# A change to a kernel

A Trainium2 kernel in raw Bass. Each change is traced through the code before it is run; then its result is given, and at the end why.

## The inputs

The reference program's inputs, by name, type and shape:

~~~text
x: float32 [12500, 64]
src: int32 [200000]
dst: int32 [200000]
edge_attr_32: float32 [200000, 32]
edge_type_8: int32 [200000]
edge_weight1: float32 [200000, 1]
L0_gnn_W1n: float32 [64, 128]
L0_gnn_b1n: float32 [128]
L0_gnn_W2n: float32 [128, 64]
L0_gnn_b2n: float32 [64]
L0_gnn_W1e: float32 [32, 64]
L0_gnn_b1e: float32 [64]
L0_gnn_W2e: float32 [64, 64]
L0_gnn_b2e: float32 [64]
L0_gnn_res_w: float32 [1]
L0_gnn_dp_scale: float32 [1]
L0_gnn_gamma: float32 [64]
L0_gnn_beta: float32 [64]
L1_gnn_weight: float32 [4, 64, 64]
L1_gnn_w_comp: float32 [8, 4]
L1_gnn_h_bias: float32 [64]
~~~

## The kernel

This version passes the check below. Parts that the changes do not touch are left out, as marked.

~~~python
import concourse.bass as bass
from concourse import mybir
from contextlib import ExitStack
def kernel_body(
    nc: bass.Bass,
    x: bass.AP,
    src: bass.AP,
    dst: bass.AP,
    edge_attr: bass.AP,
    edge_type: bass.AP,
    edge_weight: bass.AP,
    W1n: bass.AP,
# ... lines 13 to 27 left out
):
# ... lines 29 to 34 left out
    P = 128
    N, F = x.shape
    E, DE = edge_attr.shape
    R, B = w_comp.shape
# ... lines 39 to 41 left out
    NB = -(-N // P)
# ... lines 43 to 45 left out
    J = 4
    ST = P * J
    FULL = E // ST
    TAIL_P = (E - FULL * ST) // J
    assert TAIL_P * J == E - FULL * ST and 0 < TAIL_P < P
    TAIL_ROWS = [min(P, max(0, E - FULL * ST - j * P)) for j in range(J)]
    TAIL_FULL = TAIL_ROWS.count(P)
    TAIL_REST = TAIL_ROWS[TAIL_FULL]
    assert TAIL_REST and not any(TAIL_ROWS[TAIL_FULL + 1 :]) and P == J * DE
    BODY = 10
    BODIES = FULL // BODY
    assert FULL == BODY * BODIES
    TILES = FULL + 1
    V = 2
    HALF = BODY // V
    TURN = 2 * HALF
    LAST = FULL // V
    LOOPS = LAST // TURN
    assert LAST * V == FULL and LAST == LOOPS * TURN + HALF and BODIES == 2 * LOOPS + 1
    CH, REST = 5, 3
    CHUNKS = (NB - REST) // CH + 1
    assert CH * (CHUNKS - 1) + REST == NB and REST <= CH and CH * F <= 512
    EARLY = 3
    RC = FULL // P
    R_REST = FULL - RC * P
# ... lines 71 to 77 left out
    with ctx:
# ... lines 79 to 82 left out
        def sem(name):
            return ctx.enter_context(nc.semaphore(name))
# ... lines 85 to 89 left out
        onehot_x = work[:, 0 : J * P].rearrange("p (j n) -> p j n", j=J)
        at_w = J * P
        msg = work[:, at_w : at_w + 2 * V * J * F].rearrange("p (r q f) -> p r q f", r=2, f=F)
        at_w += 2 * V * J * F
        onehot = work[:, at_w : at_w + 2 * V * J * P].rearrange("p (r q n) -> p r q n", r=2, n=P)
# ... lines 95 to 104 left out
        RCH = RC + 2
# ... lines 106 to 113 left out
        rows = sb("rows", [P, BODY, J, F])
# ... lines 115 to 150 left out
        b2e_3 = sb("b2e_3", [3, V * J * F], bf16)
# ... lines 152 to 164 left out
        RECORD, LAST_RECORD = 4 * HALF, 4 * LAST
        control = sb("control", [1, 4 * (LAST + 1)], i32)
# ... lines 167 to 169 left out
        chunk_ends = work[0:1, at_w : at_w + CHUNKS - 1]
        at_w += CHUNKS - 1
        is_below = work[0:1, at_w : at_w + BODIES * (CHUNKS - 1)].rearrange("o (i c) -> o i c", c=CHUNKS - 1)
# ... lines 173 to 176 left out
        ps_T = pb("ps_T", [P, 512])
        ps_z = pb("ps_z", [P, 512])
        ps_o = [pb(f"ps_o{k}", [P, 512]) for k in range(2)]
        ps_agg0 = pb("ps_agg0", [P, 512])
        ps_agg1 = pb("ps_agg1", [P, 512])
# ... lines 182 to 191 stand in the diff
        node_psT = [ps_T, ps_agg0]
        list_banks = [ps_o[0], ps_o[1], ps_z, ps_fin]
        s_hidden_const = sem("s_hidden_const")
# ... lines 195 to 211 left out
        x_turned = sem("x_turned")
# ... lines 213 to 234 left out
        s_out = sem("s_out")
        attr_loaded = [sem(f"attr_loaded{h}") for h in range(2)]
        first_loaded = sem("first_loaded")
# ... lines 238 to 264 stand in the diff
        normed = [sem(f"normed{l}") for l in range(2)]
        fin_read = [sem(f"fin_read{l}") for l in range(2)]
        block_copied = [sem(f"block_copied{l}") for l in range(2)]
        block_turned = [sem(f"block_turned{l}") for l in range(2)]
        chunk_zeroed = sem("chunk_zeroed")
        block = ctx.enter_context(nc.Block())
        MSG_LEAD, HID_LEAD, MM1_LEAD = 3, 1, 1
        MM2_LEAD, SUM_LEAD, ADD_LEAD = 1, 2, [2, 3]
        def is_fixed(p):
            return isinstance(p, int)
        def pairs_of(halves):
            if is_fixed(halves) and halves >= BODIES:
                return LAST - HALF + EARLY if halves == BODIES else LAST + 1
            return halves * HALF
        def blocks_in(c):
            return REST if is_fixed(c) else CH
        def record_of(p, u, i):
            return LAST_RECORD if is_fixed(p) and p == LAST else i * (2 * RECORD) + u // HALF % 2 * RECORD
        def further_first(p, u, i):
            at = record_of(p, u, i) + (3 if is_fixed(p) and p == LAST else 3 * HALF + u % HALF)
            return control[0:1, at : at + 1] if is_fixed(at) else control[0:1, bass.ds(at, 1)]
        def width(p):
            return 1 if is_fixed(p) and p == LAST else V
        def next_chunk(engine, done, limit, k, work_on):
            engine.reg_load(limit, final[0:1, bass.ds(k, 1)])
            with engine.If(engine.snap(done) < engine.snap(limit)):
                work_on(engine.snap(done, min_val=0, max_val=CHUNKS - 2))
                engine.reg_add(done, done, 1)
        def part_of_chunk(engine, done, limit, k, part, work_on):
            engine.reg_load(limit, final[0:1, bass.ds(k, 1)])
            with engine.If(engine.snap(done) < engine.snap(limit)):
                work_on(engine.snap(done, min_val=0, max_val=CHUNKS - 2), PARTS[part])
                if part == len(PARTS) - 1:
                    engine.reg_add(done, done, 1)
        def remaining_chunks(engine, done, limit, work_on):
            engine.reg_load(limit, final[0:1, BODIES + 1 : BODIES + 2])
            with engine.While(lambda: engine.snap(done) < engine.snap(limit)):
                work_on(engine.snap(done, min_val=0, max_val=CHUNKS - 2))
                engine.reg_add(done, done, 1)
            work_on(CHUNKS - 1)
# ... lines 305 to 340 left out
        NORM_AFTER = 1
        PARTS = ((0, 2), (2, 4), (4, CH))
        PART_AFTER = (2, 3, 4)
# ... lines 344 to 350 stand in the diff
            sp.dma_start(x_sb[:, 0:FIRST, :], x_main[:, 0:FIRST, :]).then_inc(s_x_first, 16)
            sp.wait_ge(s_zero, 4)
            for o, a in HIDDEN_CONSTS:
# ... lines 354 to 368 left out
            def load_attr(h, g):
                sp.dma_start(
                    attr[:, h, :, :].rearrange("p u (t q) -> p (u t) q", t=V), attr_groups[g]
# ... lines 372 to 375 left out
            rel_main = (CHUNKS - 1) * CH * P * R
            rel_chunks = rel_table[0:rel_main].rearrange("(c b p r) f -> c p b (r f)", b=CH, p=P, r=R)
            rel_last = rel_table[rel_main:].rearrange("(b p r) f -> p b (r f)", p=P, r=R)
            out_chunks = out[0 : (CHUNKS - 1) * CH * P, :].rearrange("(c b p) f -> c p b f", b=CH, p=P)
            def store_rel(c):
                parts = [(b, b + 1) for b in range(REST)] if is_fixed(c) else [(0, CH)]
                for lo, hi in parts:
                    sp.wait_ge(rel_staged, c * CH + hi)
                    sp.sem_inc(loads_begun, 1)
                    table = rel_last if is_fixed(c) else rel_chunks[c]
# ... lines 386 to 396 left out
            def layer0_loads():
                sp.reg_mov(done, 0)
                with sp.Fori(0, LOOPS - 1) as i:
                    for h in range(2):
                        sp.wait_ge(attr_turned, i * TURN + (h + 1) * HALF)
                        load_attr(h, i * 2 + (2 + h))
                        next_chunk(sp, done, limit, i * 2 + h, store_rel)
                sp.wait_ge(attr_turned, (BODIES - 2) * HALF)
                load_attr(0, BODIES - 1)
                next_chunk(sp, done, limit, BODIES - 3, store_rel)
                sp.wait_ge(attr_turned, (BODIES - 1) * HALF)
                load_attr_tail()
                next_chunk(sp, done, limit, BODIES - 2, store_rel)
            def layer1_stores():
                sp.reg_mov(done, 0)
                with sp.Fori(0, BODIES - 1) as i:
                    sp.wait_ge(added[1][1], i * HALF + (HALF + ADD_LEAD[1]))
                    next_chunk(sp, done, limit, i + 1, store_out)
            for o, a in SCALE_CONSTS:
                sp.dma_start(o, a).then_inc(s_scale_const, 16)
            for o, a in EDGE_CONSTS:
                sp.dma_start(o, a).then_inc(s_edge_const, 16)
            sp.dma_start(first_i, src_begin).then_inc(first_loaded, 16)
# ... lines 420 to 424 left out
            for q in range(V * J):
# ... lines 426 to 438 left out
            sp.wait_ge(s_out, 16 * (CHUNKS + 1))
        @block.gpsimd
        def _(pool):
# ... lines 442 to 486 left out
            def gather(l, t):
# ... lines 488 to 490 left out
                else:
                    lists = src_ix if t < BODY else src_turned
                if l == 0 and t == 0:
                    pool.wait_ge(first_taken, 1)
# ... lines 495 to 508 stand in the diff
                if l == 1:
                    pool.wait_ge(row_taken, 4)
# ... lines 511 to 513 left out
        def _(act):
# ... lines 515 to 540 left out
            nc.scalar.copy(
                src_ix[:, :, :], ps_fin[:, 0 : J * BODY].rearrange("p (j t) -> p t j", j=J)
# ... lines 543 to 546 left out
            lead = act.alloc_register("act_lead")
            def count(p):
                return lead
            def edge_lower(p):
                act.wait_ge(mm1_done, p + 1 + MM1_LEAD if is_fixed(p) else count(p))
                nc.scalar.activation(
                    low_pair, ps_z[:, :], ACT.Identity, bias=b1e_low[:], scale=SLOPE
                ).then_inc(low_ready, 1)
            def step(p):
                if not is_fixed(p):
                    edge_lower(p)
                    act.reg_add(lead, lead, 1)
                    return
                if p + 2 <= LAST:
                    edge_lower(p + 2)
            def stage_weights(k, h, n):
                nc.scalar.copy(
                    ps_o[h][:, 0 : n * J],
                    enorm[:, bass.ds(k * BODY, n), :].rearrange("p t j -> p (t j)"),
                ).then_inc(weights_staged, 1)
            copied, rooted, limit = (act.alloc_register(f"act_{n}") for n in ("copied", "rooted", "limit"))
            tabled = act.alloc_register("act_tabled")
            def root(count, n):
                act.wait_ge(var_ready, count)
                of_blocks = var[:, 0:n]
                nc.scalar.activation(of_blocks, of_blocks, ACT.Sqrt, bias=eps_c[:], scale=1.0 / F).then_inc(std_ready, 1)
            def copy_blocks(l, c, halves):
                if isinstance(c, int):
                    return
                act.wait_ge(half_done[l], halves)
                act.wait_ge(added[l][1], pairs_of(halves) + ADD_LEAD[1])
                act.wait_ge(block_turned[l], c * CH + 1)
                nc.scalar.copy(to_turn, acc[:, 0, bass.ds(c * (CH * P), CH * P)]).then_inc(block_copied[l], 1)
            def copy0(c, halves):
                copy_blocks(0, c, halves)
                if isinstance(c, int):
                    act.wait_ge(block_turned[0], c * CH + (REST + 1))
                else:
                    act.wait_ge(block_copied[0], c + 1)
                act.sem_inc(root_tables, 1)
                n = (REST + 1 if is_fixed(c) else CH) * P
                nc.scalar.copy(
                    acc[:, 0, bass.ds(c * (CH * P), n)], zero_c[:].to_broadcast([P, n])
# ... lines 590 to 593 left out
            def finish1(c, halves):
                copy_blocks(1, c, halves)
                root(c + (2 * CHUNKS + 1), blocks_in(c))
            def rel_copies(c, part=None):
                lo, hi = part or (0, blocks_in(c))
                if lo == 0:
# ... lines 600 to 603 left out
                    act.sem_inc(copies_begun, 1)
                def turned(b):
                    act.wait_ge(x_turned, c * CH + (b + 1))
                    nc.scalar.copy(xT[:, b % 2, :], ps_xT[0:F, :]).then_inc(xT_ready, 1)
                turned(lo)
                for b in range(lo, hi):
# ... lines 610 to 612 left out
                    nc.scalar.copy(rel_rows[:, b, :], ps_rel[b % 2][:, :]).then_inc(rel_staged, 1)
# ... lines 614 to 618 left out
            for n, o in ((SRC, src_turned), (WEIGHT, enorm)):
                for c, bank in enumerate(list_banks):
                    act.wait_ge(list_turned, n * 4 + c + 1)
                    t = min(P, FULL - c * P)
                    turned = bank[:, :].rearrange("p (j t) -> p t j", j=J)
                    nc.scalar.copy(o[:, c * P : c * P + t, :], turned[:, 0:t, :]).then_inc(list_taken, 1)
                for j, p in ((slice(0, TAIL_FULL), P), (slice(TAIL_FULL, TAIL_FULL + 1), TAIL_REST)):
                    nc.scalar.copy(o[0:p, FULL, j], turned[0:p, t, j]).then_inc(list_taken, 1)
            act.reg_mov(tabled, 0)
            act.reg_mov(copied, 0)
            act.reg_mov(rooted, 0)
            act.wait_ge(s_control, 1)
            act.sem_inc(mm1_done, MM1_LEAD)
            edge_lower(0)
            edge_lower(1)
            def half_of_layer0(k, pairs):
                for u, p in enumerate(pairs):
                    step(p)
                    if u == NORM_AFTER:
                        next_chunk(act, rooted, limit, k, roots0)
                    if u in PART_AFTER:
                        part_of_chunk(act, tabled, limit, k, PART_AFTER.index(u), rel_copies)
            act.reg_mov(lead, 4)
            with act.Fori(0, LOOPS) as i:
                for h in range(2):
                    half_of_layer0(i * 2 + h, [i * TURN + (h * HALF + u) for u in range(HALF)])
                    next_chunk(act, copied, limit, i * 2 + (h + 1), lambda c: copy0(c, i * 2 + (h + 1)))
            first = LAST - HALF
            step(first)
            next_chunk(act, rooted, limit, BODIES - 1, roots0)
            step(first + 1)
            next_chunk(act, tabled, limit, BODIES - 1, rel_copies)
            step(first + 2)
            next_chunk(act, copied, limit, BODIES, lambda c: copy0(c, BODIES))
            next_chunk(act, rooted, limit, BODIES, roots0)
            step(first + 3)
# ... lines 655 to 666 stand in the diff
            with act.Fori(0, LOOPS - 1) as i:
                for h in range(2):
                    half_of_layer1(i, h)
            for h in range(2):
                half_of_layer1(LOOPS - 1, h)
            next_chunk(act, copied, limit, BODIES, lambda c: finish1(c, BODIES))
            remaining_chunks(act, copied, limit, lambda c: finish1(c, BODIES + 1))
        @block.vector
        def _(dve):
            steps = [0]
            def link(ins):
                steps[0] += 1
                ins.then_inc(s_dve, 1)
# ... lines 680 to 690 left out
            def node_store(q, k):
                dve.wait_ge(node_mm2, q + 1)
                nc.vector.tensor_tensor(
                    xt_all[:, bass.ds(q * 2, 2), :],
                    ps_o[k][:, 0 : 2 * F].rearrange("p (b f) -> p b f", b=2),
                    b2n_r[:].rearrange("p (o f) -> p o f", o=1).to_broadcast([P, 2, F]),
                    ALU.add,
                ).then_inc(node_out, 1)
            def take_part(t):
                link(nc.vector.tensor_copy(b2e_parts[:, t, :], (b2e_res if t else b2e_f)[:]))
                if t == 2:
                    dve.sem_inc(s_b2e, 1)
# ... lines 703 to 713 left out
            def rel_add(b):
                link(nc.vector.tensor_tensor(rel_w[:], rel_w[:], rel_terms, ALU.add))
                if b == B - 1:
                    dve.sem_inc(rel_w_ready, 1)
# ... lines 718 to 775 left out
            for c, bank in enumerate(list_banks):
# ... lines 777 to 780 left out
                if n == P:
                    dve.sem_inc(rel_taken, 1)
            for j, p in ((slice(0, TAIL_FULL), P), (slice(TAIL_FULL, TAIL_FULL + 1), TAIL_REST)):
                link(relative(rel[0:p, FULL : FULL + 1, j], turned[0:p, n : n + 1, j], FULL, 1))
            dve.sem_inc(rel_taken, 1)
# ... lines 786 to 792 left out
            step = 1
# ... lines 794 to 808 left out
            dve.sem_inc(s_control, 1)
            def row_of(o, sources, types):
                return nc.vector.scalar_tensor_tensor(o, sources, float(R), types, ALU.mult, ALU.add)
            for c, bank in enumerate(list_banks):
# ... lines 813 to 815 left out
                tiles = slice(c * P, c * P + n)
                turned = bank[:, :].rearrange("p (j t) -> p t j", j=J)
                link(row_of(row_ix[:, tiles, :], src_turned[:, tiles, :], turned[:, 0:n, :]))
                if n == P:
                    dve.sem_inc(row_taken, 1)
            for j, p in ((slice(0, TAIL_FULL), P), (slice(TAIL_FULL, TAIL_FULL + 1), TAIL_REST)):
                link(row_of(row_ix[0:p, FULL, j], src_turned[0:p, FULL, j], turned[0:p, n, j]))
            dve.sem_inc(row_taken, 1)
            window = [[dve.alloc_register(f"dve_window{u}{t}") for t in range(V)] for u in range(HALF)]
            further = [dve.alloc_register(f"dve_further{u}") for u in range(HALF)]
            x_done, shift, left, lead, landed, staged = (
                dve.alloc_register(f"dve_{n}") for n in ("x_done", "shift", "left", "lead", "landed", "staged")
            )
            def count(p, ahead, offset):
                return p + 1 + ahead + offset if is_fixed(p) else lead
            def spans_of_half(i, h):
                at = i * (2 * RECORD) + h * RECORD
                n = 3 * HALF
                dve.reg_load(
                    further + [window[u][t] for t in range(V) for u in range(HALF)],
                    control[0:1, at : at + n] if is_fixed(at) else control[0:1, bass.ds(at, n)],
# ... lines 837 to 839 left out
            def one_hot(o, r, q):
                return nc.vector.tensor_tensor(
                    o,
                    iota_ps.rearrange("p (o n) -> p o n", o=1).to_broadcast([P, q, P]),
                    r.rearrange("p (j o) -> p j o", o=1).to_broadcast([P, q, P]),
                    ALU.is_equal,
                )
            def add_window(first, bank, at):
                for g in range(2):
                    f = slice(g * F, (g + 1) * F)
                    a = acc[f, 0, bass.ds(first, P)]
                    last = nc.vector.tensor_tensor(a, a, bank[f, at + g * P : at + (g + 1) * P], ALU.add)
                return last
# ... lines 853 to 860 stand in the diff
                    dve.reg_load(left, further_first(p, u, i))
                    dve.wait_ge(added[l][1], p + (1 + ADD_LEAD[1]))
                    dve.reg_sub(further[r], further[r], left)
                    for t in range(width(p)):
                        if t:
                            dve.reg_mov(left, further[r])
                        with dve.While(lambda: dve.snap(left) > 0):
                            dve.reg_add(x_done, x_done, 1)
                            moved = rel[:, TILES, :]
                            k = dve.snap(left, min_val=1, max_val=NB)
                            one = rel_pairs[:, bass.ds(p, 1), t * J : (t + 1) * J].rearrange("p o j -> p (o j)")
                            nc.vector.tensor_scalar(
                                moved, one, shifts[:, bass.ds(k, 1)], None, ALU.subtract
                            ).then_inc(rel_moved[l], 1)
                            dve.wait_ge(rel_moved[l], dve.snap(x_done))
                            one_hot(onehot_x, moved, J).then_inc(x_onehot_ready[l], 1)
                            dve.wait_ge(x_scattered[l], dve.snap(x_done))
                            dve.reg_mul(shift, left, P)
                            dve.reg_add(shift, shift, window[r][t])
                            add_window(dve.snap(shift, min_val=0, max_val=NB * P), ps_x, 0).then_inc(x_added[l], 1)
                            dve.wait_ge(x_added[l], dve.snap(x_done))
                            dve.reg_sub(left, left, 1)
                    dve.reg_mov(further[r], 0)
            def main_one_hot(p, r):
                q = width(p) * J
                of_pair = rel_pairs[:, bass.ds(p, 1), 0:q].rearrange("p o j -> p (o j)")
                one_hot(onehot[:, r, 0:q, :], of_pair, q)
            def edge_hidden(p):
                dve.wait_ge(low_ready, count(p, 0, 0))
                nc.vector.scalar_tensor_tensor(
                    hid_pair, ps_z[:, :], b1e_c[:], low_pair, ALU.add, ALU.max
                ).then_inc(hid_ready, 1)
            def attr_turn(p, u, turns):
# ... lines 894 to 931 stand in the diff
            def over_features(ap, n):
                return ap[:, 0:n].rearrange("p (b o) -> p b o", o=1).to_broadcast([P, n, F])
            def over_blocks(ap, n):
# ... lines 935 to 945 stand in the diff
                link_c(nc.vector.tensor_reduce(mean[:, 0:n], values, axis=AX.X, op=ALU.add))
                link_c(nc.vector.scalar_tensor_tensor(
                    apart, over_features(mean, n), -1.0 / F, values, ALU.mult, ALU.add))
                link_c(nc.vector.tensor_tensor(squared, apart, apart, ALU.mult))
                nc.vector.tensor_reduce(var[:, 0:n], squared, axis=AX.X, op=ALU.add).then_inc(var_ready, 1)
                if scaled:
                    link_c(nc.vector.tensor_tensor(apart, apart, over_blocks(gamma_r[:], n), ALU.mult))
                dve.wait_ge(std_ready, count)
                link_c(nc.vector.reciprocal(inv_std[:, 0:n], var[:, 0:n]))
                if kept is not None:
                    dve.wait_ge(x_turned, kept * CH)
                    dve.sem_inc(norms_begun, 1)
                    dve.wait_ge(x_kept, kept)
                    dve.sem_inc(norms_begun, 1)
                return nc.vector.tensor_tensor(target, apart, over_features(inv_std, n), ALU.mult)
            def finish0(c):
                link_c, taken = in_chunk(c, 0)
# ... lines 963 to 966 left out
                link_c(nc.vector.scalar_tensor_tensor(values, values, scale_c[:], x_c, ALU.mult, ALU.add))
# ... lines 968 to 971 left out
                assert taken[0] == STEPS0, taken
                dve.sem_inc(fin_read[0], 1)
                dve.sem_inc(normed[0], 1)
            def finish1(c):
                link_c, taken = in_chunk(c, 1)
                n = blocks_in(c)
                values = centred[:, 0:n, :]
                dve.wait_ge(x_kept, CHUNKS)
# ... lines 980 to 982 left out
                link_c(nc.vector.scalar_tensor_tensor(values, values, 0.0, x_c, ALU.max, ALU.add))
                link_c(layer_norm(link_c, n, c + (2 * CHUNKS + 1), x_c))
                dve.sem_inc(fin_read[1], 1)
                dve.sem_inc(normed[1], 1)
                assert taken[0] == STEPS1, taken
            def last_step(l):
                dve.wait_ge(added[l][1], LAST + ADD_LEAD[1])
                span_of_last()
                add_sums(l, LAST, HALF, 0)
                dve.wait_ge(added[l][0], LAST + 1 + ADD_LEAD[0])
                dve.sem_inc(added[l][1], 1)
                extras(l, LAST, HALF, LOOPS)
                dve.sem_inc(half_done[l], 1)
            def step0(p, u, i):
# ... lines 997 to 1027 stand in the diff
                spans_of_half(i, h)
                for u in range(HALF):
                    (step0, step1)[l](first + u, h * HALF + u, i)
                    if u == NORM_AFTER:
                        next_chunk(dve, done, limit, k, finish_chunk)
                dve.sem_inc(half_done[l], 1)
            def layer(l, finish_chunk):
# ... lines 1035 to 1046 stand in the diff
                spans_of_half(LOOPS, 0)
                for u in range(HALF):
                    (step0, step1)[l](LAST - HALF + u, u, LOOPS)
                    if u == 0:
                        next_chunk(dve, done, limit, BODIES - 1, finish_chunk)
                    if u == EARLY - 1:
                        dve.sem_inc(half_done[l], 1)
                        next_chunk(dve, done, limit, BODIES, finish_chunk)
# ... lines 1055 to 1063 left out
            dve.wait_ge(chunk_zeroed, CHUNKS)
            layer(1, finish1)
        @block.tensor
        def _(pe):
# ... lines 1068 to 1071 left out
            def node_first(q, k):
                pe.wait_ge(node_copied, q + 1)
                for b in range(2):
                    last = nc.tensor.matmul(
                        node_z[k][:, b * P : (b + 1) * P], W1n_d[:, b, :], node_xT[k], start=True, stop=True
                    )
                last.then_inc(node_mm1, 1)
            def node_second(q, k):
                pe.wait_ge(node_hid, q + 1)
                for b in range(2):
                    last = nc.tensor.matmul(
# ... lines 1083 to 1085 left out
                last.then_inc(node_mm2, 1)
# ... lines 1087 to 1103 left out
            for j in range(J):
                last = nc.tensor.transpose(
                    ps_fin[:, j * BODY : (j + 1) * BODY], first_f[:, j * P : (j + 1) * P], ident[0:BODY, 0:BODY])
            last.then_inc(first_turned, 1)
            pe.wait_ge(s_spans, 1)
            for v in range(2):
                for c in range(RCH):
                    rows_c = (P, R_REST, 1)[max(0, c - RC + 1)]
                    at = FULL if c == RCH - 1 else c * P
                    last = nc.tensor.matmul(
# ... lines 1114 to 1117 left out
            last.then_inc(s_bcast, 1)
            def turn(n, c):
                bank, rows_c = list_banks[min(c, RC)], (P, R_REST, 1)[max(0, c - RC + 1)]
                sizes, at = (TAIL_ROWS, R_REST) if c == RCH - 1 else ([P] * J, 0)
                for j, m in enumerate(sizes):
                    if m == 0:
                        continue
                    last = nc.tensor.transpose(
# ... lines 1126 to 1149 left out
            left, x_done, lead = (pe.alloc_register(f"pe_{n}") for n in ("left", "x_done", "lead"))
            def count(p, offset):
                return p + 1 + offset if is_fixed(p) else lead
            def edge_first(p):
                w = width(p) * P
                by_edge = attrT[:, 0:w].rearrange("k (t j q) -> k t q j", j=J, q=DE)
                pe.wait_ge(attr_turned, count(p, 0))
                for pr in range(2):
                    last = nc.tensor.matmul(
                        ps_z[:, pr * V * P : pr * V * P + w], W1e_d[:, pr, :], by_edge, start=True, stop=True
                    )
                last.then_inc(mm1_done, 1)
            def edge_second(p, u):
                w, bank = width(p), ps_o[u % 2]
                pe.wait_ge(hid_ready, count(p, HID_LEAD))
                nc.tensor.matmul(
                    bank[:, 0 : w * J * F], ones_3[:], b2e_3[:, 0 : w * J * F], start=True, stop=False,
                    skip_group_check=True,
                )
                for t in range(w):
                    for pr in range(2):
                        at, z = (t * 2 + pr) * P, (pr * V + t) * P
                        last = nc.tensor.matmul(
                            bank[:, at : at + P], hid_pair[:, z : z + P], W2e_d[:],
# ... lines 1174 to 1183 stand in the diff
            def furthers_of_half(i, h):
                at = i * (2 * RECORD) + h * RECORD
                pe.reg_load(further_of, control[0:1, at : at + HALF] if is_fixed(at) else control[0:1, bass.ds(at, HALF)])
            def scatter(l, p, u, i):
# ... lines 1188 to 1198 stand in the diff
                    for t in range(width(p)):
                        if t:
                            pe.reg_mov(left, further)
                        with pe.While(lambda: pe.snap(left) > 0):
                            pe.reg_sub(left, left, 1)
# ... lines 1204 to 1210 stand in the diff
                scatter(0, p, u, i)
                if not is_fixed(p) or p + 2 <= LAST:
                    edge_second(p + 2, u)
                if not is_fixed(p) or p + 3 <= LAST:
                    edge_first(p + 3)
                if not is_fixed(p):
                    pe.reg_add(lead, lead, 1)
            done, limit, tabled = (pe.alloc_register(f"pe_{n}") for n in ("done", "limit", "tabled"))
            def finish(l, c):
                pe.wait_ge(fin_read[l], c + 1)
                if isinstance(c, int):
                    pe.wait_ge(half_done[l], BODIES + 1)
                    pe.wait_ge(added[l][1], LAST + 1 + ADD_LEAD[1])
                else:
                    pe.wait_ge(block_copied[l], c + 1)
                for b in range(blocks_in(c)):
                    if isinstance(c, int):
                        block = acc[:, 0, (c * CH + b) * P : (c * CH + b + 1) * P]
                    else:
                        block = to_turn[:, b * P : (b + 1) * P]
                    nc.tensor.matmul(
                        ps_fin[:, b * F : (b + 1) * F], block, fold[:], start=True, stop=True,
                    ).then_inc(block_turned[l], 1)
            def finish0(c):
# ... lines 1235 to 1243 stand in the diff
                    nc.tensor.matmul(
                        ps_xT[0:F, :], fresh[:, b, :], ident[:], start=True, stop=True,
                    ).then_inc(x_turned, 1)
                turned(lo)
                for b in range(lo, hi):
                    pe.wait_ge(xT_ready, c * CH + (b + 1))
                    if b + 1 < hi:
                        turned(b + 1)
                    if b >= lo + 2:
                        pe.wait_ge(rel_staged, c * CH + (b - 1))
                    nc.tensor.matmul(
                        ps_rel[b % 2][:, :], xT[:, b % 2, :], rel_w[:].rearrange("p r f -> p (r f)"), start=True, stop=True,
                    ).then_inc(rel_made, 1)
# ... lines 1257 to 1263 stand in the diff
            pe.reg_mov(tabled, 0)
            pe.reg_mov(x_done, 0)
            pe.wait_ge(s_control, 1)
            pe.wait_ge(rel_w_ready, 1)
            pe.wait_ge(s_b2e3, 16 * V * J)
            pe.wait_ge(s_edge_const, 16 * len(EDGE_CONSTS))
# ... lines 1270 to 1277 stand in the diff
                edge_first(p + 1)
            def half0(k, h, i, first):
                furthers_of_half(i, h)
                for u in range(HALF):
# ... lines 1282 to 1288 stand in the diff
                    half0(i * 2 + h, h, i, i * TURN + h * HALF)
                    next_chunk(pe, done, limit, i * 2 + (h + 1), finish0)
            first = LAST - HALF
# ... lines 1292 to 1302 stand in the diff
            pe.reg_mov(done, 0)
            pe.reg_mov(x_done, 0)
            pe.reg_mov(lead, 4)
            def half1(i, h, first):
                furthers_of_half(i, h)
                for u in range(HALF):
                    scatter(1, first + u, h * HALF + u, i)
                    if not is_fixed(first):
                        pe.reg_add(lead, lead, 1)
                    if is_fixed(first) and u == EARLY - 1:
                        next_chunk(pe, done, limit, BODIES, finish1)
            with pe.Fori(0, LOOPS) as i:
                for h in range(2):
                    half1(i, h, i * TURN + h * HALF)
                    next_chunk(pe, done, limit, i * 2 + (h + 1), finish1)
            half1(LOOPS, 0, LAST - HALF)
            scatter(1, LAST, HALF, LOOPS)
# ... lines 1320 to 1342 left out
~~~

## The check

Each version is built for the chip and then run in the instruction-level simulator with its race detector on. The run must end, and the outputs must be finite and agree with the reference within bounds. A version can fail by a data race, a semaphore race, a deadlock, NaN or inf, wrong values, a read of memory that it has not written, or a refusal by the build. The simulator fills memory that was never written with NaN and refuses most reads of bytes that still belong to an earlier tile. The race detector takes semaphore waits and drains, with what follows from them, as order. Queue order serves between TensorE's matmuls and transposes, except in the row-tile case below; on another engine it does not order a compute instruction's write after an earlier compute instruction's read, whatever the distance. It also counts as data races, when nothing orders them, two engines on one PSUM bank and 32-partition quadrant, reads included; two matmuls from different row tiles of one tiling mode into one bank and quadrant; and two Pool instructions in which different Q7 cores both read or both write the same 16 partitions, the cores being counted from each operand's start partition. A wait on an engine's compute instruction covers its earlier compute instructions. Most reads of SBUF or PSUM bytes last written under another tensor's name are refused, padding included.

## Change 1, to the kernel above

~~~diff
--- before.py
+++ after.py
@@ -182,10 +182,10 @@
         ps_x = pb("ps_x", [P, 512])
         ps_fin = pb("ps_fin", [P, 512])
         iota_ps = ps_x[:, 2 * P : 3 * P]
-        ps_xT = ps_T[:, V * P : (V + 1) * P]
-        sums = [[[ps_agg0, ps_agg1], [ps_agg0, ps_agg1]], [[ps_agg0, ps_agg1], [ps_z, ps_T]]]
+        ps_xT = ps_x[:, 3 * P : 4 * P]
+        sums = [ps_agg0, ps_agg1]
         ps_span = [ps_agg0, ps_agg1]
-        ps_rel = [ps_fin, ps_agg0]
+        ps_rel = [ps_fin, ps_T]
         centred = ps_fin[:, 0 : CH * F].rearrange("p (b f) -> p b f", f=F)
         inv_std = ps_fin[:, CH * F : CH * F + CH]
         node_z = [ps_z, ps_x]
@@ -238,27 +238,27 @@
         first_cast = sem("first_cast")
         first_turned = sem("first_turned")
         first_taken = sem("first_taken")
-        gathered = [[sem(f"gathered{l}_{u}") for u in range(BODY)] for l in range(2)]
+        gathered = [[sem(f"gathered{l}_{u}") for u in range(HALF)] for l in range(2)]
         attr_turned = sem("attr_turned")
         turns_begun = sem("turns_begun")
         mm1_done = sem("mm1_done")
         low_ready = sem("low_ready")
         hid_ready = sem("hid_ready")
         mm2_done = sem("mm2_done")
-        msg_ready = [[sem(f"msg_ready{l}_{v}") for v in range(V)] for l in range(2)]
+        msg_ready = [sem(f"msg_ready{l}") for l in range(2)]
         weights_staged = sem("weights_staged")
         rel_moved = [sem(f"rel_moved{l}") for l in range(2)]
         copies_begun = sem("copies_begun")
         norms_begun = sem("norms_begun")
         products_begun = sem("products_begun")
         loads_begun = sem("loads_begun")
-        scattered = [[sem(f"scattered{l}_{v}") for v in range(V)] for l in range(2)]
+        scattered = [sem(f"scattered{l}") for l in range(2)]
         added = [[sem(f"added{l}_{v}") for v in range(V)] for l in range(2)]
         half_done = [sem(f"half_done{l}") for l in range(2)]
         x_onehot_ready = [sem(f"x_onehot_ready{l}") for l in range(2)]
         x_scattered = [sem(f"x_scattered{l}") for l in range(2)]
         x_added = [sem(f"x_added{l}") for l in range(2)]
-        chunk_steps = sem("chunk_steps")
+        chunk_step = [sem(f"chunk_step{k}") for k in range(14)]
         var_ready = sem("var_ready")
         std_ready = sem("std_ready")
         root_tables = sem("root_tables")
@@ -344,7 +344,7 @@
         FIRST = 4
         CUT = 28
         NODE_STORES = PAIRS // 2 + 1
-        TILE_GATHERS = 16 * J
+        PAIR_GATHERS = 16 * J * V
         @block.sync
         def _(sp):
             x_main = x[0 : (NB - 1) * P, :].rearrange("(b p) f -> p b f", p=P)
@@ -495,14 +495,14 @@
                 if l == 0 and t == BODY:
                     pool.wait_ge(list_taken, 6)
                 if t >= BODY:
-                    pool.wait_ge(msg_ready[l][t % V], (t - BODY) // V + 1 + MSG_LEAD)
+                    pool.wait_ge(msg_ready[l], (t - BODY) // V + 1 + MSG_LEAD)
                 for j, n in enumerate(TAIL_ROWS if t == FULL else [P] * J):
                     if n == 0:
                         continue
                     nc.gpsimd.indirect_dma_start(
                         rows[0:n, t % BODY, j, :], None, table,
                         bass.IndirectOffsetOnAxis(ap=lists[0:n, t, j : j + 1], axis=0),
-                    ).then_inc(gathered[l][t % BODY], 16)
+                    ).then_inc(gathered[l][t // V % HALF], 16)
             for l in range(2):
                 ready, count = ((table_ready, 16 * NODE_STORES), (table2_ready, 16 * (CHUNKS - 1 + REST)))[l]
                 pool.wait_ge(ready, count)
@@ -655,12 +655,12 @@
             next_chunk(act, tabled, limit, BODIES, rel_copies)
             step(first + 4)
             remaining_chunks(act, copied, limit, finish0)
-            act.wait_ge(msg_ready[0][0], LAST + 1 + MSG_LEAD)
+            act.wait_ge(msg_ready[0], LAST + 1 + MSG_LEAD)
             for h in range(2):
                 stage_weights(h, h, BODY)
             act.reg_mov(copied, 0)
             def half_of_layer1(i, h):
-                act.wait_ge(msg_ready[1][1], i * TURN + ((h + 1) * HALF + MSG_LEAD))
+                act.wait_ge(msg_ready[1], i * TURN + ((h + 1) * HALF + MSG_LEAD))
                 k = i * 2 + (2 + h)
                 stage_weights(k, h, 1 if is_fixed(k) and k == BODIES else BODY)
                 next_chunk(act, copied, limit, i * 2 + (h + 1), lambda c: finish1(c, i * 2 + (h + 1)))
@@ -853,8 +853,11 @@
             def window_of(u, t):
                 return dve.snap(window[u % HALF][t], min_val=0, max_val=NB * P)
             def add_sums(l, p, u, v):
-                dve.wait_ge(scattered[l][v], count(p, 0, SUM_LEAD))
-                add_window(window_of(u, v), sums[l][u % 2][v], 0).then_inc(added[l][v], 1)
+                if v == 0:
+                    dve.wait_ge(scattered[l], count(p, 0, SUM_LEAD))
+                else:
+                    dve.wait_ge(added[l][0], count(p, 0, ADD_LEAD[0]))
+                add_window(window_of(u, v), sums[u % 2], v * 2 * P).then_inc(added[l][v], 1)
             def extras(l, p, u, i):
                 r = u % HALF
                 with dve.While(lambda: dve.snap(further[r]) > 0):
@@ -894,38 +897,39 @@
                 if u % HALF == 0:
                     dve.wait_ge(attr_loaded[u // HALF % 2], (turns + 1) * 16)
                     dve.sem_inc(turns_begun, 1)
+                if not is_fixed(p) or p >= 3:
+                    products_of(p - 2)
                 nc.vector.transpose(attrT[:, :], attr[:, u // HALF % 2, u % HALF, :]).then_inc(attr_turned, 1)
-            def message(l, p, u, v):
-                slot = u % HALF * V + v
+            def products_of(p):
+                dve.wait_ge(mm2_done, count(p, 0, MM2_LEAD))
+            def message(l, p, u):
+                slot, n = u % HALF, width(p) * J
                 if is_fixed(p):
-                    of_tile = TILE_GATHERS if p < LAST else 16 * (TAIL_FULL + 1)
-                    dve.wait_ge(gathered[l][slot], p // HALF * TILE_GATHERS + of_tile)
+                    of_pair = PAIR_GATHERS if p < LAST else 16 * (TAIL_FULL + 1)
+                    dve.wait_ge(gathered[l][slot], p // HALF * PAIR_GATHERS + of_pair)
                 else:
                     if slot == 0:
-                        dve.reg_add(landed, landed, TILE_GATHERS)
+                        dve.reg_add(landed, landed, PAIR_GATHERS)
                     dve.wait_ge(gathered[l][slot], landed)
-                tile = rows[:, slot, :, :]
+                tiles = rows[:, slot * V : slot * V + width(p), :, :].rearrange("p t j f -> p (t j) f")
                 if l == 0:
-                    if v == 0:
-                        dve.wait_ge(mm2_done, count(p, 0, MM2_LEAD))
-                    factor = ps_o[u % 2][:, v * J * F : (v + 1) * J * F].rearrange("p (j f) -> p j f", f=F)
+                    factor = ps_o[u % 2][:, 0 : n * F].rearrange("p (j f) -> p j f", f=F)
                 else:
                     if slot == 0 and is_fixed(p):
                         dve.wait_ge(weights_staged, p // HALF + 1)
                     elif slot == 0:
                         dve.reg_add(staged, staged, 1)
                         dve.wait_ge(weights_staged, staged)
-                    factor = ps_o[u // HALF % 2][:, slot * J : (slot + 1) * J].rearrange(
-                        "p (j o) -> p j o", o=1).to_broadcast([P, J, F])
-                nc.vector.tensor_tensor(
-                    msg[:, u % 2, v * J : (v + 1) * J, :], tile, factor, ALU.mult).then_inc(msg_ready[l][v], 1)
+                    factor = ps_o[u // HALF % 2][:, slot * V * J : slot * V * J + n].rearrange(
+                        "p (j o) -> p j o", o=1).to_broadcast([P, n, F])
+                nc.vector.tensor_tensor(msg[:, u % 2, 0:n, :], tiles, factor, ALU.mult).then_inc(msg_ready[l], 1)
             dve.wait_ge(acc_zeroed, ZERO_PARTS)
             dve.wait_ge(s_edge_const, 16 * len(EDGE_CONSTS))
             dve.sem_inc(mm2_done, MM2_LEAD)
             for l in range(2):
                 for v in range(V):
                     dve.sem_inc(added[l][v], ADD_LEAD[v])
-                    dve.sem_inc(scattered[l][v], SUM_LEAD)
+                dve.sem_inc(scattered[l], SUM_LEAD)
                 dve.sem_inc(fin_read[l], 1)
             done, limit = (dve.alloc_register(f"dve_{n}") for n in ("done", "limit"))
             STEPS0, STEPS1 = 14, 7
@@ -935,11 +939,11 @@
                 return ap.rearrange("p (o f) -> p o f", o=1).to_broadcast([P, n, F])
             def in_chunk(c, l):
                 taken = [0]
+                rounds = c + (l * CHUNKS + 1) if is_fixed(c) else dve.snap(c + (l * CHUNKS + 1))
                 def link_c(ins):
+                    ins.then_inc(chunk_step[taken[0]], 1)
+                    dve.wait_ge(chunk_step[taken[0]], rounds)
                     taken[0] += 1
-                    ins.then_inc(chunk_steps, 1)
-                    first = c * STEPS0 if l == 0 else c * STEPS1 + CHUNKS * STEPS0
-                    dve.wait_ge(chunk_steps, first + taken[0])
                 return link_c, taken
             def layer_norm(link_c, n, count, target, scaled=False, kept=None):
                 values, apart, squared = centred[:, 0:n, :], deviation[:, 0:n, :], squares[:, 0:n, :]
@@ -997,31 +1001,21 @@
                 q, n = p + 1, (u + 1) % TURN
                 if not is_fixed(p) or p + 2 <= LAST:
                     edge_hidden(p + 2)
-                if not is_fixed(p) or p > 0:
-                    dve.wait_ge(added[0][1], count(p, -1, ADD_LEAD[1]))
-                message(0, p, u, 1)
                 if not is_fixed(p) or p + 3 <= LAST:
                     attr_turn(p + 3, (u + 3) % TURN, i + (u + 3) // TURN)
-                add_sums(0, p, u, 0)
-                dve.wait_ge(added[0][0], count(p, 0, ADD_LEAD[0]))
+                else:
+                    products_of(q)
+                step(0, p, u, i, q, n)
+            def step1(p, u, i):
+                step(1, p, u, i, p + 1, (u + 1) % TURN)
+            def step(l, p, u, i, q, n):
+                if not is_fixed(p) or p > 0:
+                    dve.wait_ge(added[l][1], count(p, -1, ADD_LEAD[1]))
                 main_one_hot(q, n % 2)
-                message(0, q, n, 0)
-                add_sums(0, p, u, 1)
-                extras(0, p, u, i)
-                if not is_fixed(p):
-                    dve.reg_add(lead, lead, 1)
-            def step1(p, u, i):
-                q, n = p + 1, (u + 1) % TURN
-                if not is_fixed(p) or p > 0:
-                    dve.wait_ge(added[1][1], count(p, -1, ADD_LEAD[1]))
-                main_one_hot(q, n % 2)
-                message(1, q, n, 0)
-                add_sums(1, p, u, 0)
-                dve.wait_ge(added[1][0], count(p, 0, ADD_LEAD[0]))
-                if width(q) == V:
-                    message(1, q, n, 1)
-                add_sums(1, p, u, 1)
-                extras(1, p, u, i)
+                message(l, q, n)
+                for v in range(V):
+                    add_sums(l, p, u, v)
+                extras(l, p, u, i)
                 if not is_fixed(p):
                     dve.reg_add(lead, lead, 1)
             def half(l, k, h, i, first, finish_chunk):
@@ -1035,12 +1029,12 @@
                 dve.reg_mov(done, 0)
                 dve.reg_mov(x_done, 0)
                 dve.reg_mov(lead, 3)
-                dve.reg_mov(landed, TILE_GATHERS)
+                dve.reg_mov(landed, PAIR_GATHERS)
                 dve.reg_mov(staged, 1)
                 main_one_hot(0, 0)
-                message(l, 0, 0, 0)
-                if l == 1:
-                    message(l, 0, 0, 1)
+                if l == 0:
+                    products_of(0)
+                message(l, 0, 0)
                 with dve.Fori(0, LOOPS) as i:
                     for h in range(2):
                         half(l, i * 2 + h, h, i, i * TURN + h * HALF, finish_chunk)
@@ -1174,10 +1168,10 @@
                             start=False, stop=(t == w - 1 and pr == 1), skip_group_check=True,
                         )
                 last.then_inc(mm2_done, 1)
-            def sum_by_target(data, hot, bank):
+            def sum_by_target(data, hot, bank, at):
                 for jj in range(2):
                     last = nc.tensor.matmul(
-                        bank[:, 0 : 2 * P], data[:, 2 * jj : 2 * jj + 2, :], hot[:, 2 * jj : 2 * jj + 2, :],
+                        bank[:, at : at + 2 * P], data[:, 2 * jj : 2 * jj + 2, :], hot[:, 2 * jj : 2 * jj + 2, :],
                         start=(jj == 0), stop=(jj == 1),
                     )
                 return last
@@ -1188,11 +1182,11 @@
                 r, further = u % 2, further_of[u % HALF]
                 if is_fixed(p) and p == LAST:
                     pe.reg_load(further, control[0:1, LAST_RECORD : LAST_RECORD + 1])
+                pe.wait_ge(msg_ready[l], count(p, MSG_LEAD))
                 for t in range(width(p)):
-                    pe.wait_ge(msg_ready[l][t], count(p, MSG_LEAD))
                     of_tile = slice(t * J, (t + 1) * J)
-                    sum_by_target(msg[:, r, of_tile, :], onehot[:, r, of_tile, :], sums[l][r][t]).then_inc(
-                        scattered[l][t], 1)
+                    last = sum_by_target(msg[:, r, of_tile, :], onehot[:, r, of_tile, :], sums[r], t * 2 * P)
+                last.then_inc(scattered[l], 1)
                 with pe.While(lambda: pe.snap(further) > 0):
                     pe.reg_load(left, further_first(p, u, i))
                     pe.reg_sub(further, further, left)
@@ -1204,7 +1198,7 @@
                             pe.reg_add(x_done, x_done, 1)
                             pe.wait_ge(x_onehot_ready[l], pe.snap(x_done))
                             sum_by_target(
-                                msg[:, r, t * J : (t + 1) * J, :], onehot_x, ps_x
+                                msg[:, r, t * J : (t + 1) * J, :], onehot_x, ps_x, 0
                             ).then_inc(x_scattered[l], 1)
                     pe.reg_mov(further, 0)
             def step0(p, u, i):
@@ -1235,9 +1229,8 @@
                 finish(0, c)
             def finish1(c):
                 finish(1, c)
-            def rel_products(c, pairs, part=None):
+            def rel_products(c, part=None):
                 lo, hi = part or (0, blocks_in(c))
-                pe.wait_ge(added[0][0], pairs + ADD_LEAD[0])
                 pe.wait_ge(normed[0], c + 1)
                 pe.sem_inc(products_begun, 1)
                 def turned(b):
@@ -1257,7 +1250,7 @@
                 pe.wait_ge(rel_staged, c * CH + hi)
             def finish_whole0(c):
                 finish0(c)
-                rel_products(c, LAST + 1)
+                rel_products(c)
             for l in range(2):
                 pe.sem_inc(block_turned[l], 1)
             pe.reg_mov(done, 0)
@@ -1270,8 +1263,7 @@
             pe.wait_ge(list_taken, 12)
             pe.sem_inc(hid_ready, HID_LEAD)
             for l in range(2):
-                for v in range(V):
-                    pe.sem_inc(msg_ready[l][v], MSG_LEAD)
+                pe.sem_inc(msg_ready[l], MSG_LEAD)
             edge_first(0)
             for p in range(2):
                 edge_second(p, p)
@@ -1282,7 +1274,7 @@
                     step0(first + u, h * HALF + u, i)
                     if u in PART_AFTER:
                         part_of_chunk(
-                            pe, tabled, limit, k, PART_AFTER.index(u), lambda c, part: rel_products(c, first + (u + 1), part))
+                            pe, tabled, limit, k, PART_AFTER.index(u), rel_products)
             pe.reg_mov(lead, 4)
             with pe.Fori(0, LOOPS) as i:
                 for h in range(2):
@@ -1292,11 +1284,11 @@
             furthers_of_half(LOOPS, 0)
             step0(first, 0, LOOPS)
             step0(first + 1, 1, LOOPS)
-            next_chunk(pe, tabled, limit, BODIES - 1, lambda c: rel_products(c, first + 2))
+            next_chunk(pe, tabled, limit, BODIES - 1, rel_products)
             step0(first + 2, 2, LOOPS)
             next_chunk(pe, done, limit, BODIES, finish0)
             step0(first + 3, 3, LOOPS)
-            next_chunk(pe, tabled, limit, BODIES, lambda c: rel_products(c, first + 4))
+            next_chunk(pe, tabled, limit, BODIES, rel_products)
             step0(first + 4, 4, LOOPS)
             step0(LAST, HALF, LOOPS)
             remaining_chunks(pe, done, limit, finish_whole0)
~~~

### Trace

1. The hunks, in order.
- Banks: `ps_xT` moves from `ps_T` to `ps_x[:, 384:512]`; `sums` becomes `[ps_agg0, ps_agg1]`, one bank per pair parity; `ps_rel[1]` moves from `ps_agg0` to `ps_T`.
- Semaphores: `gathered` per pair slot (5 per layer); `msg_ready` and `scattered` one per layer; `chunk_steps` becomes 14 `chunk_step`.
- `PAIR_GATHERS` = 16·4·2 = 128.
- Pool: waits on `msg_ready[l]`, increments `gathered[l][t // V % HALF]`.
- ScalarE: two waits renamed to the merged `msg_ready`.
- `add_sums`: v=0 waits `scattered[l]`, v=1 waits `added[l][0]`; columns `v*256`.
- `attr_turn` gains `products_of(p - 2)`; `message` covers a whole pair and loses its `mm2_done` wait.
- `link_c` uses one semaphore per step, value `rounds`.
- `step0` and `step1` share `step`; the prologue gains `products_of(0)`.
- `sum_by_target` gains `at`; `scatter` waits once and increments once.
- `rel_products` loses `pe.wait_ge(added[0][0], pairs + ADD_LEAD[0])`.

2. Gathers. Tiles 0 and 1 give 8 DMAs, 128 on `gathered[l][0]`; `message(l, 0, 0)` waits 0 + 128. Tiles 10 and 11 reuse slot 0 after `msg_ready[l]` ≥ 0 + 1 + 3 = 4, which is message 0 done, so the next round's increments follow the earlier wait. In the loop `landed` starts at 128 and gains 128 at q = 5, giving 256. The tail tile has t = FULL, slot 0, and waits `LAST // HALF * 128 + 16 * (TAIL_FULL + 1)`. Every wait is a full count of the DMAs in flight.

3. `mm2_done`. It starts at 1; pair q done means q + 2. In the loop `lead` = p + 3. `attr_turn(p + 3)` calls `products_of(p + 1)`, which waits `lead` = p + 3, so pair p + 1 = q is done before `message(0, q, n)` reads `ps_o[n % 2]`. With fixed p the count is (p + 1) + 1 + 1, the same. For p + 3 > LAST the `else` branch waits for q directly. The prologue lines that call `attr_turn` for the first pairs are left out. No cycle: TensorE's `edge_second(p + 1)` runs in its step p − 1, after message p − 1 and `hid_ready`, both issued earlier on VectorE.

4. `ps_o` reuse in layer 0. TensorE step p writes `ps_o[u % 2]` in `edge_second(p + 2, u)`. The last reader was message p. `scatter` first waits `msg_ready` ≥ `lead` = p + 4, which is message p done. Closed by that wait. `attrT` is rewritten by `attr_turn(p + 3)` after `edge_hidden(p + 2)` waited `low_ready`, which follows `mm1_done` for pair p + 2.

5. `msg` and `onehot` slot reuse. Step p writes slot (p + 1) % 2, last read by `scatter(p − 1)`. `add_sums(l, p − 1, u, 0)` waited `scattered` for that pair, and `extras` waited `x_scattered`. Ordered.

6. `sums` banks. `scatter(p)` writes columns 0:256 and 256:512 of `sums[p % 2]`; both groups close before the next `start`, and a start clears bits, not data. The last reader is `add_sums(p − 2)`. VectorE step p − 1 waits `added[l][1]` ≥ `lead` = p + 2 = 3 + (p − 1) increments, so pair p − 2 is added, and then issues message p, which TensorE waits for. VectorE reads `sums[p % 2]` while TensorE writes the other bank. The v=1 wait is `lead` = p + 3 = 2 + (p + 1), pair p's first add. The removed wait in `rel_products` guarded `ps_agg0`, which `ps_rel` no longer uses.

7. `chunk_step`. Layer 0 chunk c brings each of 14 semaphores to c + 1; after the layer all hold CHUNKS; layer 1 waits c + CHUNKS + 1 on the first 7. The counts agree.

8. `ps_rel[1] = ps_T`. The printed uses of `ps_T` are the node phase, `ps_xT` and layer-1 `sums`; the last two leave it. TensorE writes `ps_rel[b % 2]` after `rel_staged` for b − 2, and each part ends on `rel_staged` ≥ `c * CH + hi`. No conflict shows.

9. `ps_xT` in bank `ps_x`. The same bank holds `iota_ps = ps_x[:, 2 * P : 3 * P]`, which `one_hot` reads on VectorE over all 128 partitions in every `main_one_hot`. TensorE writes `ps_xT[0:F, :]` in `turned(b)` and ScalarE reads it in `nc.scalar.copy(xT[:, b % 2, :], ps_xT[0:F, :])`. With `add_window` using g·F for two halves of 128 partitions, F = 64, so quadrants 0 and 1 are shared. The Trainium skill, "PSUM — Partial Sum Buffer", states that two engines on one bank and quadrant collide even at disjoint columns, reads against reads included. Before the change `ps_xT` sat in `ps_T`, which VectorE did not read in layer 0.

10. Is `turned` ordered against `main_one_hot`? TensorE runs `rel_products` after its `step0` of pair p at u in (2, 3, 4). By then it has waited `msg_ready` for message p, `hid_ready` for pair p + 2 and `attr_turned` for pair p + 3. In the new VectorE step p the order is `edge_hidden(p + 2)`, `attr_turn(p + 3)`, the `added` wait, then `main_one_hot(p + 1)`. So TensorE's latest knowledge ends at the transpose just before `main_one_hot(p + 1)`. The other wait, `normed[0]` ≥ c + 1, is raised after VectorE step u = 1, earlier still.

11. The reverse order. Before `main_one_hot(p + 1)` VectorE has waited `low_ready` for pair p + 2 and `mm2_done` for pair p + 1, both from TensorE's step p − 1, which precede `rel_products` after step p. It waits on neither `x_turned`, `xT_ready` nor `rel_staged` there. Example: u = 2 of a half in which chunk 0 is due; TensorE writes `ps_x[0:64, 384:512]` while VectorE reads `ps_x[:, 256:384]`, with no wait either way. ScalarE's read of `ps_xT` is equally unordered against that VectorE read. A few lines of `rel_copies` are left out, but they hold ScalarE waits, and TensorE's lines around `turned(lo)` show no such wait.

12. When is it met? `part_of_chunk` runs when `tabled` < `final[k]`, which depends on data. `next_chunk(pe, tabled, …, rel_products)` after `step0(first + 1)` and `step0(first + 3)` has the same exposure. The dedicated parts exist for chunks finished during the loop, so the path runs with CHUNKS > 1 and edges ordered by target. The `extras` path writes and reads `ps_x[:, 0:256]` as a further partner.

13. Weighing. The semaphore counts of steps 2, 3 and 7 agree and no cycle was found. The missing order of steps 10 and 11 does not depend on timing: the first chunk tabled inside layer 0 puts TensorE and ScalarE on bank `ps_x`, quadrants 0 and 1, unordered with VectorE's read of `iota_ps`. The forecast is a data race by PSUM bank conflict.

Verdict before the run: it fails with a data race (chance of passing: 6 in 100).

### Result

The version failed with a data race.

~~~text
PsumBankConflict: PSUM bank conflict (core 0): PE WRITE(ps_x) and the earlier DVE READ(ps_x) both use PSUM bank 6, partitions 0-31, and nothing orders them: the earlier instruction is DVE instruction #576 and engine PE is only synchronized with DVE instructions through #575.
Prior Instruction I-13300 : DVE TensorTensor out=[dt.float32@work_set+1536:[[6272, 128], [1, 1024]]] in=[dt.float32@ps_x_set+256:[[512, 128], [0, 8], [1, 128]], dt.float32@rel_set:R[DVE_tmp_13307][[1568, 128], [1, 8], [0, 128]]] op=AluOpType.is_equal 
Current Instruction I-18063 :  PE Matmult out=[dt.float32@ps_x_set+384:[[512, 64], [1, 128]]] in=[dt.float32@ident_set:[[128, 128], [1, 128]], dt.float32@acc_set+15232:[[25344, 128], [1, 64]]] start_tensor_calc=True stop_tensor_calc=True tile_size=(128, 64) tile_position=(0, 0)  update:S[x_turned]++1
~~~

## Trying a fix

Steps 9 to 11 found this fault. PE's unordered write is `turned` into `ps_x_set+384`; DVE #576 is the one-hot read of `ps_x_set+256`, bank 6. Moving `ps_xT` out of that bank removes the conflict. Returning it to `ps_T` requires both `ps_rel` slots in `ps_fin` and a one-block wait.

~~~diff
--- before.py
+++ after.py
@@ -183,8 +183,8 @@
         ps_fin = pb("ps_fin", [P, 512])
         iota_ps = ps_x[:, 2 * P : 3 * P]
-        ps_xT = ps_x[:, 3 * P : 4 * P]
+        ps_xT = ps_T[:, V * P : (V + 1) * P]
         sums = [ps_agg0, ps_agg1]
         ps_span = [ps_agg0, ps_agg1]
-        ps_rel = [ps_fin, ps_T]
+        ps_rel = [ps_fin, ps_fin]
         centred = ps_fin[:, 0 : CH * F].rearrange("p (b f) -> p b f", f=F)
         inv_std = ps_fin[:, CH * F : CH * F + CH]
@@ -1243,6 +1243,6 @@
                     if b + 1 < hi:
                         turned(b + 1)
-                    if b >= lo + 2:
-                        pe.wait_ge(rel_staged, c * CH + (b - 1))
+                    if b > lo:
+                        pe.wait_ge(rel_staged, c * CH + b)
                     nc.tensor.matmul(
                         ps_rel[b % 2][:, :], xT[:, b % 2, :], rel_w[:].rearrange("p r f -> p (r f)"), start=True, stop=True,
~~~

`ps_T` then holds only `ps_xT` during layer 0, so its writes and copies cannot meet `iota_ps` or a product. Each product waits until ScalarE has copied the previous one from `ps_fin`. That wait adds no cycle, since `turned(b)` and product b − 1 are issued before it. Full chunks still end on even b in `ps_fin`, so its lifetime is unchanged. Left-out ScalarE lines and a fault hidden by the first remain the risks. Chance of passing: 87 in 100.

The patched version passed the check.

The run confirms the bank move and the tighter wait together, in the simulator and not on a chip. The patch cures the fault: `ps_xT` leaves the bank of `iota_ps`. It gives up the overlap of product b with ScalarE's copy of product b − 1. "requires both `ps_rel` slots in `ps_fin`" is too strong: the original kernel had `ps_xT` in `ps_T` with `ps_rel = [ps_fin, ps_agg0]` and a wait on `added[0][0]`. With the merged `sums`, that wait would have to be on `added[0][1]`, since VectorE now reads both halves of a pair from one bank.

## Why change 1 failed

The deciding rule comes from the message and from the Trainium skill, "PSUM — Partial Sum Buffer": two engines on one bank and quadrant collide even at disjoint columns. In the original kernel `iota_ps` also lay in `ps_x`, but `ps_xT` sat in `ps_T`, and the writes to `ps_x` in TensorE's `scatter` waited on `x_onehot_ready`.

On a chip (not run), the same skill page says an overlap raises `PSUM_COLLISION` and mostly gives readers wrong data, here a wrong one-hot.

The trace in hindsight. Steps 9 to 11 decided it: step 9 found the shared bank, and step 10 placed TensorE's knowledge at the transpose just before `main_one_hot(p + 1)`, which fits "through #575". Step 10 is too wide in one case: when pair p has further windows, `scatter` waits on `x_onehot_ready`, which VectorE raises after `main_one_hot(p + 1)`, so that read is covered. The open partner is then the `add_window` read of `ps_x` in `extras`, named in step 12.

The result settles two doubts. F = 64, inferred in step 9, shows in the 64 output partitions. Step 12 rested on a guess about the data, and the chunk path did run; the register address on `rel_set` puts the read inside the loop. `work_set+1536` is `onehot` slot 0, so q is even, likely u = 2 of the second half. Steps 3 and 11 had left-out lines. The second conflict, ScalarE's read of `ps_xT`, was not run into; the patched version lacks it.

To carry over. When a PSUM view is moved into spare columns of another bank, list every engine that touches that bank and quadrant in the same phase, constant reads such as `iota_ps` included, and find what orders each pair of accesses by different engines.
